# A change to a kernel

A Trainium2 kernel in raw Bass. Each change is traced through the code before it is run; then its result is given, and at the end why.

## The inputs

From the reference program:

~~~python
kernel_name = 'mk_adj_preln_d2_adj_r2_39f15f'
~~~

The reference program's inputs, by name, type and shape:

~~~text
x: float32 [32, 256, 512]
adj: float32 [256, 256]
L0_gnn_wq: float32 [256]
L0_gnn_wk: float32 [256]
L0_gnn_bm: float32 [256]
L1_gnn_W_lang: float32 [512, 512]
L1_gnn_W_grav: float32 [512, 512]
L1_gnn_W_V: float32 [512, 512]
L1_gnn_W_O: float32 [512, 512]
L1_gnn_gate_logit: float32 []
L1_gnn_log_sigma: float32 []
~~~

## The kernel

This version passes the check below. Parts that the changes do not touch are left out, as marked.

~~~python
import concourse.bass as bass
from concourse import mybir
from contextlib import ExitStack
def adjacency_two_layer_kernel(nc: bass.Bass, x, adj, adj_ext, bm, w_lang_t, w_grav_t, w_v, w_o_t,
                               gate_logit, log_sigma, out):
    fp32, fp32r = mybir.dt.float32, mybir.dt.float32r
    ALU = mybir.AluOpType
    ACT = mybir.ActivationFunctionType
    AX = mybir.AxisListType
    B, C, N = x.shape
    PAIRS = B // 2
    CB, NB = C // 128, N // 128
    LN_EPS, TINY = 1e-5, 1e-8
    SLOPE = 0.01
    CE = C + 2
    with ExitStack() as ctx:
        def sb(name, shape, dt=fp32):
            return ctx.enter_context(nc.sbuf_tensor(name, shape, dt))
        def sem(name):
            return ctx.enter_context(nc.semaphore(name))
        wl_hi, wl_lo = sb("wl_hi", [128, NB, N], fp32r), sb("wl_lo", [128, NB, N], fp32r)
        wg_hi, wg_lo = sb("wg_hi", [128, NB, N], fp32r), sb("wg_lo", [128, NB, N], fp32r)
        wov_hi, wov_lo = sb("wov_hi", [128, NB, N], fp32r), sb("wov_lo", [128, NB, N], fp32r)
        ae_hi, ae_lo = sb("ae_hi", [128, CB, CE], fp32r), sb("ae_lo", [128, CB, CE], fp32r)
        adjz = sb("adjz", [128, CB, C])
        bm_rows = sb("bm_rows", [128, C])
        ident = sb("ident", [128, 128])
# ... lines 28 to 32 left out
        h_hi, h_lo = sb("h_hi", [128, CB, N], fp32r), sb("h_lo", [128, CB, N], fp32r)
        hab = sb("hab", [128, 2, C])
        ha_hi, ha_lo = sb("ha_hi", [128, NB, C], fp32r), sb("ha_lo", [128, NB, C], fp32r)
        v_row = sb("v_row", [128, N])
        p_f = sb("p_f", [128, NB, N])
        p_hi, p_lo = sb("p_hi", [128, NB, N], fp32r), sb("p_lo", [128, NB, N], fp32r)
        p_sum = sb("p_sum", [128, N])
        rz_row = sb("rz_row", [128, N])
        x1 = sb("x1", [128, 2, CB, N])
        keep = sb("keep", [128, 2, CB, N])
        h2 = sb("h2", [128, 2, CB, N])
        ht_hi, ht_lo = sb("ht_hi", [128, NB, 2 * C], fp32r), sb("ht_lo", [128, NB, 2 * C], fp32r)
# ... lines 45 to 49 left out
        k_f = sb("k_f", [128, 2, CB, C])
# ... lines 51 to 57 left out
        qk = sb("qk", [128, 2, NB, 2])
# ... lines 59 to 62 left out
        col_a, col_b, col_v = sb("col_a", [128, 2, NB]), sb("col_b", [128, 2, NB]), sb("col_v", [128, 2, NB])
# ... lines 64 to 73 left out
        coef = sb("coef", [128, 2, 2, CB])
        bank = [ctx.enter_context(nc.psum_tensor(f"bank{j}", [128, 512], fp32)) for j in range(8)]
        ae_f = h2[:, 0, :, 0:CE]
        L0_BANK, SUM_BANK, L1_BANK = bank[0:2], bank[2:4], bank[4:8]
        HT_BANK = [L1_BANK[j] for j in (0, 1, 2, 3)]
        ZL_BANK = [L1_BANK[j] for j in (0, 1, 0, 1)]
        KT_BANK = [L1_BANK[j] for j in (2, 3)]
        V_BANK = [L1_BANK[j] for j in (2, 3, 0, 3)]
        GL_BANK = [L1_BANK[j] for j in (1, 2)]
        ZG_BANK = [L1_BANK[j] for j in (3, 0, 1, 2)]
        GG_BANK = [L1_BANK[j] for j in (0, 1)]
        ROW_BANK = [L1_BANK[j] for j in (2, 3)]
# ... lines 86 to 100 left out
        s_hhi = sem("s_hhi")
        s_hlo = sem("s_hlo")
        s_ha = sem("s_ha")
        s_hab = sem("s_hab")
        s_qk = sem("s_qk")
        s_hahi, s_halo = sem("s_hahi"), sem("s_halo")
# ... lines 107 to 112 left out
        s_vrow = sem("s_vrow")
        s_pf = sem("s_pf")
        s_phi, s_plo = sem("s_phi"), sem("s_plo")
        s_part = sem("s_part")
        s_num = sem("s_num")
        s_tt = sem("s_tt")
        s_zsum = sem("s_zsum")
        s_zinv = sem("s_zinv")
        s_rzt = sem("s_rzt")
        s_rz = sem("s_rz")
        s_y = sem("s_y")
        s_x1 = sem("s_x1")
        s_h2 = sem("s_h2")
        s_keep = sem("s_keep")
        s_ht = sem("s_ht")
        s_hthi, s_htlo = sem("s_hthi"), sem("s_htlo")
        s_zl, s_zg = sem("s_zl"), sem("s_zg")
        s_zhi, s_zlo = sem("s_zhi"), sem("s_zlo")
        s_v = sem("s_v")
        s_vhi, s_vlo = sem("s_vhi"), sem("s_vlo")
        s_gl, s_gg = sem("s_gl"), sem("s_gg")
        s_glc, s_ggc = sem("s_glc"), sem("s_ggc")
# ... lines 135 to 138 left out
        s_rows = sem("s_rows")
# ... lines 140 to 145 left out
        s_coef = sem("s_coef")
        s_ks = sem("s_ks")
# ... lines 148 to 153 left out
        def run(eng, step):
            step(-1, False, False, True, True)
            step(0, False, True, True, True)
            with eng.Fori(1, PAIRS - 2) as i:
                step(i, True, True, True, True)
            step(PAIRS - 2, True, True, True, False)
            step(PAIRS - 1, True, True, False, False)
            step(PAIRS, True, False, False, False)
# ... lines 162 to 165 left out
            def load(p, b):
                sp.dma_start(x_in[:, b], x_v[bass.ds(2 * p + b, 1)].rearrange("b p t n -> p (b t) n")
                             ).then_inc(s_xin[b], 16)
            def store(i, b):
                sp.wait_ge(s_out, 4 * i + 2 * b + 2)
                sp.dma_start(out_v[bass.ds(2 * i + b, 1)].rearrange("b p t n -> p (b t) n"), keep[:, b]
                             ).then_inc(s_stored[b], 16)
# ... lines 173 to 187 left out
            def step(i, late, l1, l0, ahead):
                p = i + 1
                for b in range(2):
                    if late:
                        store(i - 1, b)
                    if ahead:
                        sp.wait_ge(s_x1, 2 * p + b + 1)
                        load(p + 1, b)
# ... lines 196 to 209 left out
            def norm_scale(layer, p, b):
                n = 2 * p + b + 1
                j = 2 * layer + b
                pool.wait_ge(s_var[layer], n)
                pool.tensor_tensor(rstd[:, j], var[:, j], minus_half[:], ALU.pow).then_inc(s_rstd[layer], 1)
                pool.wait_ge(s_rstd[layer], n)
                pool.tensor_tensor(nmr[:, j], nmean[:, j], rstd[:, j], ALU.mult).then_inc(s_nmr[layer], 1)
            def h_low(p, b):
                pool.wait_ge(s_hhi, 2 * p + b + 1)
                pool.wait_ge(s_ha, 8 * p + 4 * b)
                pool.tensor_tensor(h_lo[:], h[:], h_hi[:].bitcast(fp32), ALU.subtract).then_inc(s_hlo, 1)
# ... lines 221 to 229 left out
            def mask_scaled(i, b):
                pool.wait_ge(s_rows, 2 * i + b + 1)
                for t in range(CB):
                    last = pool.tensor_tensor(k_f[:, b, t], adjz[:, t], rows[:, b, 0], ALU.mult)
                last.then_inc(s_mrn, 1)
            def inverse_norm(i, b):
                pool.wait_ge(s_sqlm, 2 * i + b + 1)
                pool.tensor_tensor(r_norm[:, b], sq_lm[:, b], minus_half[:], ALU.pow).then_inc(s_rn, 1)
            def step(i, late, l1, l0, ahead):
                p = i + 1
                if late:
                    mask_scaled(i - 1, 0)
                    mask_scaled(i - 1, 1)
                if l0:
                    p_total(p, 0)
                    norm_scale(0, p, 1)
                    h_low(p, 1)
                    norm_scale(1, p, 0)
                if l1:
                    inverse_norm(i, 0)
                    inverse_norm(i, 1)
                if l0:
                    p_total(p, 1)
                if ahead:
                    norm_scale(0, p + 1, 0)
                    h_low(p + 1, 0)
                if l0:
                    norm_scale(1, p, 1)
# ... lines 258 to 261 left out
        def _(act):
            def copy(o, i):
                return act.activation(o, i, ACT.Copy)
# ... lines 265 to 268 left out
            def h_make(p, b):
                n = 2 * p + b
                act.wait_ge(s_xin[b], 16 * p + 16)
                act.wait_ge(s_nmr[0], n + 1)
                act.wait_ge(s_hlo, n)
                for t in range(CB):
                    last = act.activation(h[:, t], x_in[:, b, t], ACT.Relu, scale=rstd[:, b, t:t + 1],
                                          bias=nmr[:, b, t:t + 1])
                last.then_inc(s_h, 1)
                act.wait_ge(s_h, n + 1)
                act.wait_ge(s_ha, 8 * p + 4 * b)
                copy(h_hi[:], h[:]).then_inc(s_hhi, 1)
            def ha_high(p, b, blocks=range(NB)):
                act.wait_ge(s_num, 4 * p + 2 * b)
                for j in blocks:
                    act.wait_ge(s_hab, 8 * p + 4 * b + j + 1)
                    copy(ha_hi[:, j], hab[:, j % 2]).then_inc(s_hahi, 1)
            def columns(p, b):
                act.wait_ge(s_arg, 2 * p + b + 1)
                act.activation(col_v[:, b], k_pos[:, b], ACT.Exp, scale=SLOPE - 1.0)
                act.activation(col_a[:, b], q_less[:, b], ACT.Exp)
                act.activation(col_b[:, b], q_less[:, b], ACT.Exp, scale=SLOPE).then_inc(s_cols, 1)
            def v_rows(p, b):
                act.wait_ge(s_vt, 2 * p + b + 1)
                act.wait_ge(s_pf, 8 * p + 4 * b)
                copy(v_row[:], L0_BANK[1][:]).then_inc(s_vrow, 1)
            def p_high(p, b):
                act.wait_ge(s_num, 4 * p + 2 * b)
                for j in range(NB):
                    act.wait_ge(s_pf, 8 * p + 4 * b + j + 1)
                    copy(p_hi[:, j], p_f[:, j]).then_inc(s_phi, 1)
            def rz_rows(p, b):
                act.wait_ge(s_rzt, 2 * p + b + 1)
                act.wait_ge(s_y, 4 * p + 2 * b)
                copy(rz_row[:], L0_BANK[1][:]).then_inc(s_rz, 1)
            def h2_make(p, b):
                act.wait_ge(s_nmr[1], 2 * p + b + 1)
                act.wait_ge(s_x1, 2 * p + b + 1)
                act.wait_ge(s_ht, 4 * p)
                for t in range(CB):
                    last = act.activation(h2[:, b, t], x1[:, b, t], ACT.Relu, scale=rstd[:, 2 + b, t:t + 1],
                                          bias=nmr[:, 2 + b, t:t + 1])
                last.then_inc(s_h2, 1)
            def ht_high(i, blocks):
                for f in blocks:
                    act.wait_ge(s_ht, 4 * i + f + 1)
                    act.wait_ge(s_v, 4 * i)
                    act.wait_ge(s_zg, 4 * i)
                    copy(ht_hi[:, :, f * 128:(f + 1) * 128],
                         HT_BANK[f][:].rearrange("p (t n) -> p t n", t=NB)).then_inc(s_hthi, 1)
            def z_high(i, kind, e, s_z, psum):
                act.wait_ge(s_z, 4 * i + e + 1)
                if kind == 0:
                    act.wait_ge(s_gg, 2 * i)
                else:
                    act.wait_ge(s_gl, 2 * i + 2)
                copy(z_hi[:, e], psum[:]).then_inc(s_zhi, 1)
            def v_high(i, f, late):
                act.wait_ge(s_v, 4 * i + f + 1)
                if late:
                    act.wait_ge(s_kv, 4 * i - 2 + f // 2 * 2)
                copy(v_hi[:, f], V_BANK[f][:]).then_inc(s_vhi, 1)
            def gram_copy(i, b, g, psum, s_g, s_copied):
                act.wait_ge(s_g, 2 * i + b + 1)
                act.wait_ge(s_k, 4 * i)
                copy(g[:, b].rearrange("p t n -> p (t n)"), psum[:]).then_inc(s_copied, 1)
            def kt_high(i, b):
                act.wait_ge(s_kt, 2 * i + b + 1)
                act.wait_ge(s_kv, 4 * i)
                copy(kt_hi[:, b].rearrange("p t n -> p (t n)"), KT_BANK[b][:]).then_inc(s_kthi, 1)
            def row_copy(i, b):
                act.wait_ge(s_bc, 2 * i + b + 1)
                act.wait_ge(s_mrn, 2 * i)
                act.wait_ge(s_dist, 2 * i)
                copy(rows[:, b].rearrange("p t n -> p (t n)"), ROW_BANK[b][:]).then_inc(s_rows, 1)
            def exponentials(i, b):
                act.wait_ge(s_dist, 2 * i + b + 1)
                act.wait_ge(s_csq, 2 * i + b + 1)
                act.wait_ge(s_gate, 7)
                for t in range(CB):
                    act.activation(g_g[:, b, t], g_g[:, b, t], ACT.Exp, scale=sig[:, 4:5],
                                   bias=c_sq[:, b, t:t + 1]).then_inc(s_exp, 1)
            def keep_copy(i, b):
                act.wait_ge(s_x1, 2 * i + b + 1)
                act.wait_ge(s_stored[b], 16 * i)
                copy(keep[:, b], x1[:, b]).then_inc(s_keep, 1)
            def step(i, late, l1, l0, ahead):
                p = i + 1
                if l0:
                    ha_high(p, 0, (0, 1))
                if l1:
                    ht_high(i, (0, 1))
                if late:
                    row_copy(i - 1, 0)
                    row_copy(i - 1, 1)
                if l0:
                    ha_high(p, 0, (2,))
                if l1:
                    ht_high(i, (2, 3))
                if l0:
                    ha_high(p, 0, (3,))
                if late:
                    exponentials(i - 1, 0)
                if l1:
                    z_high(i, 0, 0, s_zl, ZL_BANK[0])
                if l0:
                    columns(p, 0)
                if late:
                    exponentials(i - 1, 1)
                if l1:
                    z_high(i, 0, 1, s_zl, ZL_BANK[1])
                    z_high(i, 0, 2, s_zl, ZL_BANK[2])
                if l0:
                    v_rows(p, 0)
                if late:
                    kt_high(i - 1, 0)
                if l0:
                    p_high(p, 0)
                if l1:
                    z_high(i, 0, 3, s_zl, ZL_BANK[3])
                    v_high(i, 0, late)
                if l0:
                    h_make(p, 1)
                if late:
                    kt_high(i - 1, 1)
# ... lines 394 to 396 left out
                if l0:
                    rz_rows(p, 0)
                if l0:
                    ha_high(p, 1)
                if l1:
                    v_high(i, 2, late)
                if l0:
# ... lines 404 to 412 left out
                if l1:
                    z_high(i, 1, 0, s_zg, ZG_BANK[0])
                if l0:
                    p_high(p, 1)
                if l1:
                    z_high(i, 1, 1, s_zg, ZG_BANK[1])
                    keep_copy(i, 1)
# ... lines 420 to 447 left out
        def _(pe):
            def three(o, a_hi, a_lo, b_hi, b_lo, first, last):
                pe.matmul(o, a_hi, b_hi, start=first, stop=False)
                pe.matmul(o, a_hi, b_lo, start=False, stop=False)
                return pe.matmul(o, a_lo, b_hi, start=False, stop=last)
            def column_to_row(o, col):
                return pe.transpose(o, col.to_broadcast([128, 128]), ident[:])
            def adj_h(p, b, blocks=range(NB)):
                pe.wait_ge(s_hlo, 2 * p + b + 1)
                pe.wait_ge(s_hhi, 2 * p + b + 1)
                for j in blocks:
                    if j == 0:
                        pe.wait_ge(s_zsum, 2 * p + b)
                    elif j == 1:
                        pe.wait_ge(s_rz, 2 * p + b)
                    else:
                        pe.wait_ge(s_hab, 8 * p + 4 * b + j - 1)
                        pe.wait_ge(s_qk, 8 * p + 4 * b + j - 1)
                    for t in range(CB):
                        m = slice(j * 128, (j + 1) * 128)
                        mm = three(L0_BANK[j % 2][:, 0:CE], h_hi[:, t, m], h_lo[:, t, m],
                                   ae_hi[:, t], ae_lo[:, t], t == 0, t == CB - 1)
                    mm.then_inc(s_ha, 1)
            def q_row(p, b):
                pe.wait_ge(s_qtop, 2 * p + b + 1)
                column_to_row(L0_BANK[0][:, 0:128], q_top[:, b:b + 1]).then_inc(s_qt, 1)
            def v_to_row(p, b):
                pe.wait_ge(s_cols, 2 * p + b + 1)
                for j in range(NB):
                    mm = column_to_row(L0_BANK[1][:, j * 128:(j + 1) * 128], col_v[:, b, j:j + 1])
                mm.then_inc(s_vt, 1)
# ... lines 479 to 492 left out
            def total(p, b):
                pe.wait_ge(s_part, 6 * p + 3 * b + 3)
                pe.wait_ge(s_qmax, 2 * p + b + 1)
                for j in range(NB):
                    mm = pe.transpose(L0_BANK[0][:, j * 128:(j + 1) * 128], p_sum[:, j * 128:(j + 1) * 128], ident[:])
                mm.then_inc(s_tt, 1)
            def rz_to_row(p, b):
                pe.wait_ge(s_zinv, 2 * p + b + 1)
                pe.wait_ge(s_vrow, 2 * p + b + 1)
                for j in range(NB):
                    mm = column_to_row(L0_BANK[1][:, j * 128:(j + 1) * 128], z_inv[:, b, j:j + 1])
                mm.then_inc(s_rzt, 1)
            def h2_transpose(i, blocks):
                for f in blocks:
                    b, t = divmod(f, CB)
                    pe.wait_ge(s_h2, 2 * i + b + 1)
                    pe.wait_ge(s_ggc if f < 2 else s_rows, 2 * i)
                    for d in range(NB):
                        mm = pe.transpose(HT_BANK[f][:, d * 128:(d + 1) * 128],
                                          h2[:, b, t, d * 128:(d + 1) * 128], ident[:])
                    mm.then_inc(s_ht, 1)
            def z_block(e, hi, lo, psum, s_z):
                m = slice(e * 128, (e + 1) * 128)
                for d in range(NB):
                    mm = three(psum[:], hi[:, d, m], lo[:, d, m], ht_hi[:, d], ht_lo[:, d], d == 0, d == NB - 1)
                mm.then_inc(s_z, 1)
            def v_block(f):
                m = slice(f * 128, (f + 1) * 128)
                for d in range(NB):
                    mm = three(V_BANK[f][:], ht_hi[:, d, m], ht_lo[:, d, m], wov_hi[:, d], wov_lo[:, d],
                               d == 0, d == NB - 1)
                mm.then_inc(s_v, 1)
# ... lines 525 to 533 left out
            def rows_of(i, b):
                pe.wait_ge(s_rn, 2 * i + b + 1)
                pe.wait_ge(s_sqg, 4 * i + 2 * b + 2)
                pe.wait_ge(s_vlo, 4 * i + 4)
                for t in range(CB):
                    column_to_row(ROW_BANK[b][:, t * 128:(t + 1) * 128], r_norm[:, b, t:t + 1])
                    mm = column_to_row(ROW_BANK[b][:, C + t * 128:C + (t + 1) * 128], sq_g[:, b, t:t + 1])
                mm.then_inc(s_bc, 1)
            def k_transpose(i, b):
                pe.wait_ge(s_k, 4 * i + 2 * b + 2)
                for mb in range(CB):
                    for t in range(CB):
                        mm = pe.transpose(KT_BANK[b][:, mb * C + t * 128:mb * C + (t + 1) * 128],
                                          k_f[:, b, t, mb * 128:(mb + 1) * 128], ident[:])
                mm.then_inc(s_kt, 1)
# ... lines 549 to 558 left out
            def step(i, late, l1, l0, ahead):
                p = i + 1
                if l0:
                    adj_h(p, 0, (0, 1))
                if l1:
                    h2_transpose(i, (0, 1))
                if late:
                    rows_of(i - 1, 0)
                    rows_of(i - 1, 1)
                if l0:
                    adj_h(p, 0, (2,))
                if l1:
                    h2_transpose(i, (2, 3))
                if l0:
                    adj_h(p, 0, (3,))
                if l1:
                    pe.wait_ge(s_htlo, 4 * i + 4)
                    z_block(0, wl_hi, wl_lo, ZL_BANK[0], s_zl)
                if l0:
# ... lines 578 to 605 left out
                    v_block(1)
                if l0:
                    rz_to_row(p, 0)
                    adj_h(p, 1)
                if late:
                    if not l0:
                        pe.wait_ge(s_out, 4 * i - 2)
# ... lines 613 to 659 left out
        def _(dve):
            def minus_hi(o, f, hi):
                return dve.tensor_tensor(o, f, hi.bitcast(fp32), ALU.subtract)
            def stats(layer, src, p, b):
# ... lines 664 to 682 left out
                                  ).then_inc(s_mv[layer], 1)
                dve.wait_ge(s_mv[layer], 2 * n + 2)
                dve.tensor_tensor(var[:, j], mv[:, j, 3], mv[:, j, 4], ALU.add).then_inc(s_var[layer], 1)
            def ha_drain(p, b, blocks=range(NB)):
                def low(j):
                    n = 8 * p + 4 * b + j + 1
                    dve.wait_ge(s_hahi, n)
                    minus_hi(ha_lo[:, j], hab[:, j % 2], ha_hi[:, j]).then_inc(s_halo, 1)
                for j in blocks:
                    n = 8 * p + 4 * b + j + 1
                    dve.wait_ge(s_ha, n)
                    if j >= 2:
                        dve.wait_ge(s_halo, n - 2)
                    dve.tensor_tensor(hab[:, j % 2], L0_BANK[j % 2][:, 0:C], bm_rows[:], ALU.add).then_inc(s_hab, 1)
                    dve.tensor_copy(qk[:, b, j], L0_BANK[j % 2][:, C:CE]).then_inc(s_qk, 1)
                    if j > blocks[0]:
                        low(j - 1)
                low(blocks[-1])
                if blocks[-1] < NB - 1:
                    return
                dve.wait_ge(s_qk, 8 * p + 4 * b + 4)
                dve.tensor_reduce(q_top[:, b:b + 1], qk[:, b, :, 0], AX.X, ALU.max).then_inc(s_qtop, 1)
            def arguments(p, b):
                n = 2 * p + b + 1
                dve.wait_ge(s_qt, n)
                dve.tensor_reduce(q_max[:, b:b + 1], L0_BANK[0][:, 0:128], AX.X, ALU.max).then_inc(s_qmax, 1)
                dve.wait_ge(s_qmax, n)
                dve.tensor_scalar(q_less[:, b], qk[:, b, :, 0], q_max[:, b:b + 1], None, ALU.subtract)
                dve.tensor_scalar(k_pos[:, b], qk[:, b, :, 1], q_max[:, b:b + 1], 0.0, ALU.add, ALU.max
                                  ).then_inc(s_arg, 1)
            def p_make(p, b):
                dve.wait_ge(s_vrow, 2 * p + b + 1)
                dve.wait_ge(s_phi, 8 * p + 4 * b)
                dve.wait_ge(s_plo, 8 * p + 4 * b)
                dve.wait_ge(s_part, 6 * p + 3 * b)
                for j in range(NB):
                    dve.tensor_scalar(p_f[:, j], v_row[:], col_b[:, b, j:j + 1], col_a[:, b, j:j + 1],
                                      ALU.mult, ALU.max).then_inc(s_pf, 1)
            def p_low(p, b):
                dve.wait_ge(s_num, 4 * p + 2 * b)
                for j in range(NB):
                    dve.wait_ge(s_phi, 8 * p + 4 * b + j + 1)
                    minus_hi(p_lo[:, j], p_f[:, j], p_hi[:, j]).then_inc(s_plo, 1)
            def z_column(p, b):
                n = 2 * p + b + 1
                dve.wait_ge(s_tt, n)
                dve.tensor_reduce(z_sum[:, b], L0_BANK[0][:].rearrange("p (t n) -> p t n", t=NB), AX.X, ALU.add
                                  ).then_inc(s_zsum, 1)
                dve.wait_ge(s_zsum, n)
                dve.reciprocal(z_inv[:, b], z_sum[:, b]).then_inc(s_zinv, 1)
            def residual(p, b, l1):
                n = 2 * p + b
                dve.wait_ge(s_rz, n + 1)
                if l1:
                    dve.wait_ge(s_keep, n - 1)
                for o in range(CB):
                    dve.wait_ge(s_num, 2 * n + o + 1)
                    dve.scalar_tensor_tensor(out=x1[:, b, o], in0=SUM_BANK[o][:], scalar=0.0, in1=rz_row[:],
                                             op0=ALU.max, op1=ALU.mult).then_inc(s_y, 1)
                dve.wait_ge(s_y, 2 * n + 2)
                dve.tensor_tensor(x1[:, b], x1[:, b], x_in[:, b], ALU.add).then_inc(s_x1, 1)
            def ht_low(i, blocks):
                for f in blocks:
                    dve.wait_ge(s_hthi, 4 * i + f + 1)
                    m = slice(f * 128, (f + 1) * 128)
                    minus_hi(ht_lo[:, :, m], HT_BANK[f][:].rearrange("p (t n) -> p t n", t=NB),
                             ht_hi[:, :, m]).then_inc(s_htlo, 1)
            def z_low(i, kind, e, psum):
                dve.wait_ge(s_zhi, 8 * i + 4 * kind + e + 1)
                minus_hi(z_lo[:, e], psum[:], z_hi[:, e]).then_inc(s_zlo, 1)
            def v_low(i, f):
                dve.wait_ge(s_vhi, 4 * i + f + 1)
                minus_hi(v_lo[:, f], V_BANK[f][:], v_hi[:, f]).then_inc(s_vlo, 1)
# ... lines 756 to 765 left out
            def guard(i, b):
                dve.wait_ge(s_sql, 4 * i + 2 * b + 2)
                dve.tensor_scalar(sq_lm[:, b], sq_l[:, b], TINY * TINY, None, ALU.max).then_inc(s_sqlm, 1)
            def kernels_raw(i, b):
                dve.wait_ge(s_mrn, 2 * i + b + 1)
                for t in range(CB):
                    dve.scalar_tensor_tensor(out=k_f[:, b, t], in0=g_l[:, b, t], scalar=0.0, in1=k_f[:, b, t],
                                             op0=ALU.max, op1=ALU.mult,
                                             accum_out=deg[:, b, 0, t:t + 1]).then_inc(s_kl, 1)
            def distances(i, b):
                dve.wait_ge(s_rows, 2 * i + b + 1)
                dve.wait_ge(s_sqg, 4 * i + 2 * b + 2)
                for t in range(CB):
                    last = dve.scalar_tensor_tensor(out=g_g[:, b, t], in0=g_g[:, b, t], scalar=-2.0,
                                                    in1=rows[:, b, 1], op0=ALU.mult, op1=ALU.add)
                last.then_inc(s_dist, 1)
                dve.tensor_scalar(c_sq[:, b], sq_g[:, b], sig[:, 4:5], None, ALU.mult).then_inc(s_csq, 1)
            def kernels(i, b):
                n = 4 * i + 2 * b
                for t in range(CB):
                    dve.wait_ge(s_exp, n + t + 1)
                    dve.scalar_tensor_tensor(out=g_g[:, b, t], in0=g_g[:, b, t], scalar=1.0, in1=adjz[:, t],
                                             op0=ALU.min, op1=ALU.mult,
                                             accum_out=deg[:, b, 1, t:t + 1]).then_inc(s_kg, 1)
                dve.wait_ge(s_kl, n + 2)
                dve.wait_ge(s_kg, n + 2)
                dve.tensor_tensor(deg2[:, b, 0], deg[:, b, 0], r_norm[:, b], ALU.mult)
                dve.tensor_copy(deg2[:, b, 1], deg[:, b, 1]).then_inc(s_deg, 1)
                dve.wait_ge(s_deg, 6 * i + 3 * b + 1)
                dve.tensor_scalar(deg3[:, b], deg2[:, b], TINY, None, ALU.max).then_inc(s_deg, 1)
                dve.wait_ge(s_deg, 6 * i + 3 * b + 2)
                dve.reciprocal(deg_inv[:, b], deg3[:, b]).then_inc(s_deg, 1)
                dve.wait_ge(s_deg, 6 * i + 3 * b + 3)
                dve.scalar_tensor_tensor(out=coef[:, b, 0], in0=deg_inv[:, b, 0], scalar=gate[:, 3:4],
                                         in1=r_norm[:, b], op0=ALU.mult, op1=ALU.mult)
                dve.tensor_scalar(coef[:, b, 1], deg_inv[:, b, 1], gate[:, 4:5], None, ALU.mult
                                  ).then_inc(s_coef, 1)
                dve.wait_ge(s_coef, 2 * i + b + 1)
                for t in range(CB):
                    dve.tensor_scalar(k_f[:, b, t], k_f[:, b, t], coef[:, b, 0, t:t + 1], None, ALU.mult
                                      ).then_inc(s_ks, 1)
                for t in range(CB):
                    dve.wait_ge(s_ks, n + t + 1)
                    dve.scalar_tensor_tensor(out=k_f[:, b, t], in0=g_g[:, b, t], scalar=coef[:, b, 1, t:t + 1],
                                             in1=k_f[:, b, t], op0=ALU.mult, op1=ALU.add).then_inc(s_k, 1)
            def kt_low(i, b):
                dve.wait_ge(s_kthi, 2 * i + b + 1)
                minus_hi(kt_lo[:, b].rearrange("p t n -> p (t n)"), KT_BANK[b][:],
                         kt_hi[:, b].rearrange("p t n -> p (t n)")).then_inc(s_ktlo, 1)
            def output(i, b):
                dve.wait_ge(s_keep, 2 * i + b + 1)
                for t in range(CB):
                    dve.wait_ge(s_kv, 4 * i + 2 * b + t + 1)
                    dve.tensor_tensor(keep[:, b, t], SUM_BANK[t][:], keep[:, b, t], ALU.add).then_inc(s_out, 1)
            def step(i, late, l1, l0, ahead):
                p = i + 1
                if l0:
                    ha_drain(p, 0, (0, 1))
                if l1:
                    ht_low(i, (0, 1))
                if l0:
                    ha_drain(p, 0, (2,))
                if l1:
                    ht_low(i, (2, 3))
                if l0:
                    ha_drain(p, 0, (3,))
                if late:
                    distances(i - 1, 0)
                    kernels_raw(i - 1, 0)
                if l1:
                    z_low(i, 0, 0, ZL_BANK[0])
                if l0:
                    arguments(p, 0)
                if late:
                    kernels(i - 1, 0)
                    distances(i - 1, 1)
                    kernels_raw(i - 1, 1)
                if l1:
                    z_low(i, 0, 1, ZL_BANK[1])
                    z_low(i, 0, 2, ZL_BANK[2])
                if l0:
                    p_make(p, 0)
                if late:
                    kt_low(i - 1, 0)
                if l0:
                    p_low(p, 0)
                if l1:
                    z_low(i, 0, 3, ZL_BANK[3])
                if late:
                    output(i - 1, 0)
                    kernels(i - 1, 1)
                if l1:
                    v_low(i, 0)
                if l0:
# ... lines 860 to 864 left out
                if l1:
                    v_low(i, 1)
                if l0:
                    residual(p, 0, l1)
                    ha_drain(p, 1)
                if late:
                    output(i - 1, 1)
                if l1:
# ... lines 873 to 882 left out
                    guard(i, 1)
                    z_low(i, 1, 0, ZG_BANK[0])
                if l0:
                    p_make(p, 1)
                    p_low(p, 1)
                if l1:
                    z_low(i, 1, 1, ZG_BANK[1])
                if ahead:
# ... lines 891 to 895 left out
                if l1:
                    z_low(i, 1, 3, ZG_BANK[3])
                if l0:
                    residual(p, 1, l1)
                if l1:
                    v_low(i, 3)
                if l0:
# ... lines 903 to 933 left out
def kernel(x, adj, L0_gnn_wq, L0_gnn_wk, L0_gnn_bm, L1_gnn_W_lang, L1_gnn_W_grav, L1_gnn_W_V, L1_gnn_W_O,
# ... lines 935 to 952 left out
    args = [nc.dram_tensor(f"{n}_dram", a.shape, mybir.dt.from_np(a.dtype), kind="ExternalInput").ap()
            for n, a in arrays.items()]
    out = nc.dram_tensor("out_dram", x.shape, mybir.dt.from_np(np.dtype("float32")), kind="ExternalOutput").ap()
# ... lines 956 to 959 left out
~~~

## The check

Each version is built for the chip and then run in the instruction-level simulator with its race detector on. The run must end, and the outputs must be finite and agree with the reference within bounds. A version can fail by a data race, a semaphore race, a deadlock, NaN or inf, wrong values, a read of memory that it has not written, or a refusal by the build. The simulator fills memory that was never written with NaN and refuses most reads of bytes that still belong to an earlier tile.

## Change 1, to the kernel above

~~~diff
--- before.py
+++ after.py
@@ -278,11 +278,10 @@
                 act.wait_ge(s_h, n + 1)
                 act.wait_ge(s_ha, 8 * p + 4 * b)
                 copy(h_hi[:], h[:]).then_inc(s_hhi, 1)
-            def ha_high(p, b, blocks=range(NB)):
+            def ha_high(p, b, j):
                 act.wait_ge(s_num, 4 * p + 2 * b)
-                for j in blocks:
-                    act.wait_ge(s_hab, 8 * p + 4 * b + j + 1)
-                    copy(ha_hi[:, j], hab[:, j % 2]).then_inc(s_hahi, 1)
+                act.wait_ge(s_hab, 8 * p + 4 * b + j + 1)
+                copy(ha_hi[:, j], hab[:, j % 2]).then_inc(s_hahi, 1)
             def columns(p, b):
                 act.wait_ge(s_arg, 2 * p + b + 1)
                 act.activation(col_v[:, b], k_pos[:, b], ACT.Exp, scale=SLOPE - 1.0)
@@ -292,11 +291,10 @@
                 act.wait_ge(s_vt, 2 * p + b + 1)
                 act.wait_ge(s_pf, 8 * p + 4 * b)
                 copy(v_row[:], L0_BANK[1][:]).then_inc(s_vrow, 1)
-            def p_high(p, b):
+            def p_high(p, b, j):
                 act.wait_ge(s_num, 4 * p + 2 * b)
-                for j in range(NB):
-                    act.wait_ge(s_pf, 8 * p + 4 * b + j + 1)
-                    copy(p_hi[:, j], p_f[:, j]).then_inc(s_phi, 1)
+                act.wait_ge(s_pf, 8 * p + 4 * b + j + 1)
+                copy(p_hi[:, j], p_f[:, j]).then_inc(s_phi, 1)
             def rz_rows(p, b):
                 act.wait_ge(s_rzt, 2 * p + b + 1)
                 act.wait_ge(s_y, 4 * p + 2 * b)
@@ -309,13 +307,12 @@
                     last = act.activation(h2[:, b, t], x1[:, b, t], ACT.Relu, scale=rstd[:, 2 + b, t:t + 1],
                                           bias=nmr[:, 2 + b, t:t + 1])
                 last.then_inc(s_h2, 1)
-            def ht_high(i, blocks):
-                for f in blocks:
-                    act.wait_ge(s_ht, 4 * i + f + 1)
-                    act.wait_ge(s_v, 4 * i)
-                    act.wait_ge(s_zg, 4 * i)
-                    copy(ht_hi[:, :, f * 128:(f + 1) * 128],
-                         HT_BANK[f][:].rearrange("p (t n) -> p t n", t=NB)).then_inc(s_hthi, 1)
+            def ht_high(i, f):
+                act.wait_ge(s_ht, 4 * i + f + 1)
+                act.wait_ge(s_v, 4 * i)
+                act.wait_ge(s_zg, 4 * i)
+                copy(ht_hi[:, :, f * 128:(f + 1) * 128],
+                     HT_BANK[f][:].rearrange("p (t n) -> p t n", t=NB)).then_inc(s_hthi, 1)
             def z_high(i, kind, e, s_z, psum):
                 act.wait_ge(s_z, 4 * i + e + 1)
                 if kind == 0:
@@ -348,6 +345,11 @@
                 for t in range(CB):
                     act.activation(g_g[:, b, t], g_g[:, b, t], ACT.Exp, scale=sig[:, 4:5],
                                    bias=c_sq[:, b, t:t + 1]).then_inc(s_exp, 1)
+            def k_scaled(i, b):
+                act.wait_ge(s_coef, 2 * i + b + 1)
+                for t in range(CB):
+                    act.activation(k_f[:, b, t], k_f[:, b, t], ACT.Copy, scale=coef[:, b, 0, t:t + 1]
+                                   ).then_inc(s_ks, 1)
             def keep_copy(i, b):
                 act.wait_ge(s_x1, 2 * i + b + 1)
                 act.wait_ge(s_stored[b], 16 * i)
@@ -355,18 +357,21 @@
             def step(i, late, l1, l0, ahead):
                 p = i + 1
                 if l0:
-                    ha_high(p, 0, (0, 1))
-                if l1:
-                    ht_high(i, (0, 1))
+                    ha_high(p, 0, 0)
+                    ha_high(p, 0, 1)
+                if l1:
+                    ht_high(i, 0)
+                    ht_high(i, 1)
                 if late:
                     row_copy(i - 1, 0)
                     row_copy(i - 1, 1)
                 if l0:
-                    ha_high(p, 0, (2,))
-                if l1:
-                    ht_high(i, (2, 3))
-                if l0:
-                    ha_high(p, 0, (3,))
+                    ha_high(p, 0, 2)
+                if l1:
+                    ht_high(i, 2)
+                    ht_high(i, 3)
+                if l0:
+                    ha_high(p, 0, 3)
                 if late:
                     exponentials(i - 1, 0)
                 if l1:
@@ -374,6 +379,7 @@
                 if l0:
                     columns(p, 0)
                 if late:
+                    k_scaled(i - 1, 0)
                     exponentials(i - 1, 1)
                 if l1:
                     z_high(i, 0, 1, s_zl, ZL_BANK[1])
@@ -383,10 +389,15 @@
                 if late:
                     kt_high(i - 1, 0)
                 if l0:
-                    p_high(p, 0)
+                    p_high(p, 0, 0)
+                    p_high(p, 0, 1)
+                    p_high(p, 0, 2)
+                    p_high(p, 0, 3)
                 if l1:
                     z_high(i, 0, 3, s_zl, ZL_BANK[3])
                     v_high(i, 0, late)
+                if late:
+                    k_scaled(i - 1, 1)
                 if l0:
                     h_make(p, 1)
                 if late:
@@ -397,7 +408,10 @@
                 if l0:
                     rz_rows(p, 0)
                 if l0:
-                    ha_high(p, 1)
+                    ha_high(p, 1, 0)
+                    ha_high(p, 1, 1)
+                    ha_high(p, 1, 2)
+                    ha_high(p, 1, 3)
                 if l1:
                     v_high(i, 2, late)
                 if l0:
@@ -413,7 +427,10 @@
                 if l1:
                     z_high(i, 1, 0, s_zg, ZG_BANK[0])
                 if l0:
-                    p_high(p, 1)
+                    p_high(p, 1, 0)
+                    p_high(p, 1, 1)
+                    p_high(p, 1, 2)
+                    p_high(p, 1, 3)
                 if l1:
                     z_high(i, 1, 1, s_zg, ZG_BANK[1])
                     keep_copy(i, 1)
@@ -452,22 +469,22 @@
                 return pe.matmul(o, a_lo, b_hi, start=False, stop=last)
             def column_to_row(o, col):
                 return pe.transpose(o, col.to_broadcast([128, 128]), ident[:])
-            def adj_h(p, b, blocks=range(NB)):
-                pe.wait_ge(s_hlo, 2 * p + b + 1)
-                pe.wait_ge(s_hhi, 2 * p + b + 1)
-                for j in blocks:
-                    if j == 0:
-                        pe.wait_ge(s_zsum, 2 * p + b)
-                    elif j == 1:
-                        pe.wait_ge(s_rz, 2 * p + b)
-                    else:
-                        pe.wait_ge(s_hab, 8 * p + 4 * b + j - 1)
-                        pe.wait_ge(s_qk, 8 * p + 4 * b + j - 1)
-                    for t in range(CB):
-                        m = slice(j * 128, (j + 1) * 128)
-                        mm = three(L0_BANK[j % 2][:, 0:CE], h_hi[:, t, m], h_lo[:, t, m],
-                                   ae_hi[:, t], ae_lo[:, t], t == 0, t == CB - 1)
-                    mm.then_inc(s_ha, 1)
+            def adj_h(p, b, j):
+                if j == 0:
+                    pe.wait_ge(s_hlo, 2 * p + b + 1)
+                    pe.wait_ge(s_hhi, 2 * p + b + 1)
+                if j == 0:
+                    pe.wait_ge(s_zsum, 2 * p + b)
+                elif j == 1:
+                    pe.wait_ge(s_rz, 2 * p + b)
+                else:
+                    pe.wait_ge(s_hab, 8 * p + 4 * b + j - 1)
+                    pe.wait_ge(s_qk, 8 * p + 4 * b + j - 1)
+                for t in range(CB):
+                    m = slice(j * 128, (j + 1) * 128)
+                    mm = three(L0_BANK[j % 2][:, 0:CE], h_hi[:, t, m], h_lo[:, t, m],
+                               ae_hi[:, t], ae_lo[:, t], t == 0, t == CB - 1)
+                mm.then_inc(s_ha, 1)
             def q_row(p, b):
                 pe.wait_ge(s_qtop, 2 * p + b + 1)
                 column_to_row(L0_BANK[0][:, 0:128], q_top[:, b:b + 1]).then_inc(s_qt, 1)
@@ -502,15 +519,14 @@
                 for j in range(NB):
                     mm = column_to_row(L0_BANK[1][:, j * 128:(j + 1) * 128], z_inv[:, b, j:j + 1])
                 mm.then_inc(s_rzt, 1)
-            def h2_transpose(i, blocks):
-                for f in blocks:
-                    b, t = divmod(f, CB)
-                    pe.wait_ge(s_h2, 2 * i + b + 1)
-                    pe.wait_ge(s_ggc if f < 2 else s_rows, 2 * i)
-                    for d in range(NB):
-                        mm = pe.transpose(HT_BANK[f][:, d * 128:(d + 1) * 128],
-                                          h2[:, b, t, d * 128:(d + 1) * 128], ident[:])
-                    mm.then_inc(s_ht, 1)
+            def h2_transpose(i, f):
+                b, t = divmod(f, CB)
+                pe.wait_ge(s_h2, 2 * i + b + 1)
+                pe.wait_ge(s_ggc if f < 2 else s_rows, 2 * i)
+                for d in range(NB):
+                    mm = pe.transpose(HT_BANK[f][:, d * 128:(d + 1) * 128],
+                                      h2[:, b, t, d * 128:(d + 1) * 128], ident[:])
+                mm.then_inc(s_ht, 1)
             def z_block(e, hi, lo, psum, s_z):
                 m = slice(e * 128, (e + 1) * 128)
                 for d in range(NB):
@@ -559,18 +575,21 @@
             def step(i, late, l1, l0, ahead):
                 p = i + 1
                 if l0:
-                    adj_h(p, 0, (0, 1))
-                if l1:
-                    h2_transpose(i, (0, 1))
+                    adj_h(p, 0, 0)
+                    adj_h(p, 0, 1)
+                if l1:
+                    h2_transpose(i, 0)
+                    h2_transpose(i, 1)
                 if late:
                     rows_of(i - 1, 0)
                     rows_of(i - 1, 1)
                 if l0:
-                    adj_h(p, 0, (2,))
-                if l1:
-                    h2_transpose(i, (2, 3))
-                if l0:
-                    adj_h(p, 0, (3,))
+                    adj_h(p, 0, 2)
+                if l1:
+                    h2_transpose(i, 2)
+                    h2_transpose(i, 3)
+                if l0:
+                    adj_h(p, 0, 3)
                 if l1:
                     pe.wait_ge(s_htlo, 4 * i + 4)
                     z_block(0, wl_hi, wl_lo, ZL_BANK[0], s_zl)
@@ -606,7 +625,10 @@
                     v_block(1)
                 if l0:
                     rz_to_row(p, 0)
-                    adj_h(p, 1)
+                    adj_h(p, 1, 0)
+                    adj_h(p, 1, 1)
+                    adj_h(p, 1, 2)
+                    adj_h(p, 1, 3)
                 if late:
                     if not l0:
                         pe.wait_ge(s_out, 4 * i - 2)
@@ -683,23 +705,17 @@
                                   ).then_inc(s_mv[layer], 1)
                 dve.wait_ge(s_mv[layer], 2 * n + 2)
                 dve.tensor_tensor(var[:, j], mv[:, j, 3], mv[:, j, 4], ALU.add).then_inc(s_var[layer], 1)
-            def ha_drain(p, b, blocks=range(NB)):
-                def low(j):
-                    n = 8 * p + 4 * b + j + 1
-                    dve.wait_ge(s_hahi, n)
-                    minus_hi(ha_lo[:, j], hab[:, j % 2], ha_hi[:, j]).then_inc(s_halo, 1)
-                for j in blocks:
-                    n = 8 * p + 4 * b + j + 1
-                    dve.wait_ge(s_ha, n)
-                    if j >= 2:
-                        dve.wait_ge(s_halo, n - 2)
-                    dve.tensor_tensor(hab[:, j % 2], L0_BANK[j % 2][:, 0:C], bm_rows[:], ALU.add).then_inc(s_hab, 1)
-                    dve.tensor_copy(qk[:, b, j], L0_BANK[j % 2][:, C:CE]).then_inc(s_qk, 1)
-                    if j > blocks[0]:
-                        low(j - 1)
-                low(blocks[-1])
-                if blocks[-1] < NB - 1:
-                    return
+            def ha_take(p, b, j):
+                n = 8 * p + 4 * b + j + 1
+                dve.wait_ge(s_ha, n)
+                if j >= 2:
+                    dve.wait_ge(s_halo, n - 2)
+                dve.tensor_tensor(hab[:, j % 2], L0_BANK[j % 2][:, 0:C], bm_rows[:], ALU.add).then_inc(s_hab, 1)
+                dve.tensor_copy(qk[:, b, j], L0_BANK[j % 2][:, C:CE]).then_inc(s_qk, 1)
+            def ha_low(p, b, j):
+                dve.wait_ge(s_hahi, 8 * p + 4 * b + j + 1)
+                minus_hi(ha_lo[:, j], hab[:, j % 2], ha_hi[:, j]).then_inc(s_halo, 1)
+            def q_tops(p, b):
                 dve.wait_ge(s_qk, 8 * p + 4 * b + 4)
                 dve.tensor_reduce(q_top[:, b:b + 1], qk[:, b, :, 0], AX.X, ALU.max).then_inc(s_qtop, 1)
             def arguments(p, b):
@@ -710,19 +726,18 @@
                 dve.tensor_scalar(q_less[:, b], qk[:, b, :, 0], q_max[:, b:b + 1], None, ALU.subtract)
                 dve.tensor_scalar(k_pos[:, b], qk[:, b, :, 1], q_max[:, b:b + 1], 0.0, ALU.add, ALU.max
                                   ).then_inc(s_arg, 1)
-            def p_make(p, b):
-                dve.wait_ge(s_vrow, 2 * p + b + 1)
-                dve.wait_ge(s_phi, 8 * p + 4 * b)
-                dve.wait_ge(s_plo, 8 * p + 4 * b)
-                dve.wait_ge(s_part, 6 * p + 3 * b)
-                for j in range(NB):
-                    dve.tensor_scalar(p_f[:, j], v_row[:], col_b[:, b, j:j + 1], col_a[:, b, j:j + 1],
-                                      ALU.mult, ALU.max).then_inc(s_pf, 1)
-            def p_low(p, b):
+            def p_make(p, b, j):
+                if j == 0:
+                    dve.wait_ge(s_vrow, 2 * p + b + 1)
+                    dve.wait_ge(s_phi, 8 * p + 4 * b)
+                    dve.wait_ge(s_plo, 8 * p + 4 * b)
+                    dve.wait_ge(s_part, 6 * p + 3 * b)
+                dve.tensor_scalar(p_f[:, j], v_row[:], col_b[:, b, j:j + 1], col_a[:, b, j:j + 1],
+                                  ALU.mult, ALU.max).then_inc(s_pf, 1)
+            def p_low(p, b, j):
                 dve.wait_ge(s_num, 4 * p + 2 * b)
-                for j in range(NB):
-                    dve.wait_ge(s_phi, 8 * p + 4 * b + j + 1)
-                    minus_hi(p_lo[:, j], p_f[:, j], p_hi[:, j]).then_inc(s_plo, 1)
+                dve.wait_ge(s_phi, 8 * p + 4 * b + j + 1)
+                minus_hi(p_lo[:, j], p_f[:, j], p_hi[:, j]).then_inc(s_plo, 1)
             def z_column(p, b):
                 n = 2 * p + b + 1
                 dve.wait_ge(s_tt, n)
@@ -730,23 +745,23 @@
                                   ).then_inc(s_zsum, 1)
                 dve.wait_ge(s_zsum, n)
                 dve.reciprocal(z_inv[:, b], z_sum[:, b]).then_inc(s_zinv, 1)
-            def residual(p, b, l1):
+            def relu_over_z(p, b, o, l1):
                 n = 2 * p + b
                 dve.wait_ge(s_rz, n + 1)
                 if l1:
                     dve.wait_ge(s_keep, n - 1)
-                for o in range(CB):
-                    dve.wait_ge(s_num, 2 * n + o + 1)
-                    dve.scalar_tensor_tensor(out=x1[:, b, o], in0=SUM_BANK[o][:], scalar=0.0, in1=rz_row[:],
-                                             op0=ALU.max, op1=ALU.mult).then_inc(s_y, 1)
+                dve.wait_ge(s_num, 2 * n + o + 1)
+                dve.scalar_tensor_tensor(out=x1[:, b, o], in0=SUM_BANK[o][:], scalar=0.0, in1=rz_row[:],
+                                         op0=ALU.max, op1=ALU.mult).then_inc(s_y, 1)
+            def residual(p, b):
+                n = 2 * p + b
                 dve.wait_ge(s_y, 2 * n + 2)
                 dve.tensor_tensor(x1[:, b], x1[:, b], x_in[:, b], ALU.add).then_inc(s_x1, 1)
-            def ht_low(i, blocks):
-                for f in blocks:
-                    dve.wait_ge(s_hthi, 4 * i + f + 1)
-                    m = slice(f * 128, (f + 1) * 128)
-                    minus_hi(ht_lo[:, :, m], HT_BANK[f][:].rearrange("p (t n) -> p t n", t=NB),
-                             ht_hi[:, :, m]).then_inc(s_htlo, 1)
+            def ht_low(i, f):
+                dve.wait_ge(s_hthi, 4 * i + f + 1)
+                m = slice(f * 128, (f + 1) * 128)
+                minus_hi(ht_lo[:, :, m], HT_BANK[f][:].rearrange("p (t n) -> p t n", t=NB),
+                         ht_hi[:, :, m]).then_inc(s_htlo, 1)
             def z_low(i, kind, e, psum):
                 dve.wait_ge(s_zhi, 8 * i + 4 * kind + e + 1)
                 minus_hi(z_lo[:, e], psum[:], z_hi[:, e]).then_inc(s_zlo, 1)
@@ -780,13 +795,15 @@
                                                     in1=rows[:, b, 1], op0=ALU.mult, op1=ALU.add)
                 last.then_inc(s_dist, 1)
                 dve.tensor_scalar(c_sq[:, b], sq_g[:, b], sig[:, 4:5], None, ALU.mult).then_inc(s_csq, 1)
-            def kernels(i, b):
+            def kernels_masked(i, b):
                 n = 4 * i + 2 * b
                 for t in range(CB):
                     dve.wait_ge(s_exp, n + t + 1)
                     dve.scalar_tensor_tensor(out=g_g[:, b, t], in0=g_g[:, b, t], scalar=1.0, in1=adjz[:, t],
                                              op0=ALU.min, op1=ALU.mult,
                                              accum_out=deg[:, b, 1, t:t + 1]).then_inc(s_kg, 1)
+            def coefficients(i, b):
+                n = 4 * i + 2 * b
                 dve.wait_ge(s_kl, n + 2)
                 dve.wait_ge(s_kg, n + 2)
                 dve.tensor_tensor(deg2[:, b, 0], deg[:, b, 0], r_norm[:, b], ALU.mult)
@@ -800,10 +817,8 @@
                                          in1=r_norm[:, b], op0=ALU.mult, op1=ALU.mult)
                 dve.tensor_scalar(coef[:, b, 1], deg_inv[:, b, 1], gate[:, 4:5], None, ALU.mult
                                   ).then_inc(s_coef, 1)
-                dve.wait_ge(s_coef, 2 * i + b + 1)
-                for t in range(CB):
-                    dve.tensor_scalar(k_f[:, b, t], k_f[:, b, t], coef[:, b, 0, t:t + 1], None, ALU.mult
-                                      ).then_inc(s_ks, 1)
+            def k_sum(i, b):
+                n = 4 * i + 2 * b
                 for t in range(CB):
                     dve.wait_ge(s_ks, n + t + 1)
                     dve.scalar_tensor_tensor(out=k_f[:, b, t], in0=g_g[:, b, t], scalar=coef[:, b, 1, t:t + 1],
@@ -820,15 +835,23 @@
             def step(i, late, l1, l0, ahead):
                 p = i + 1
                 if l0:
-                    ha_drain(p, 0, (0, 1))
-                if l1:
-                    ht_low(i, (0, 1))
-                if l0:
-                    ha_drain(p, 0, (2,))
-                if l1:
-                    ht_low(i, (2, 3))
-                if l0:
-                    ha_drain(p, 0, (3,))
+                    ha_take(p, 0, 0)
+                    ha_take(p, 0, 1)
+                    ha_low(p, 0, 0)
+                    ha_low(p, 0, 1)
+                if l1:
+                    ht_low(i, 0)
+                    ht_low(i, 1)
+                if l0:
+                    ha_take(p, 0, 2)
+                    ha_low(p, 0, 2)
+                if l1:
+                    ht_low(i, 2)
+                    ht_low(i, 3)
+                if l0:
+                    ha_take(p, 0, 3)
+                    ha_low(p, 0, 3)
+                    q_tops(p, 0)
                 if late:
                     distances(i - 1, 0)
                     kernels_raw(i - 1, 0)
@@ -837,23 +860,33 @@
                 if l0:
                     arguments(p, 0)
                 if late:
-                    kernels(i - 1, 0)
+                    kernels_masked(i - 1, 0)
+                    coefficients(i - 1, 0)
+                    k_sum(i - 1, 0)
                     distances(i - 1, 1)
                     kernels_raw(i - 1, 1)
                 if l1:
                     z_low(i, 0, 1, ZL_BANK[1])
                     z_low(i, 0, 2, ZL_BANK[2])
                 if l0:
-                    p_make(p, 0)
+                    p_make(p, 0, 0)
+                    p_make(p, 0, 1)
+                    p_make(p, 0, 2)
+                    p_make(p, 0, 3)
                 if late:
                     kt_low(i - 1, 0)
                 if l0:
-                    p_low(p, 0)
+                    p_low(p, 0, 0)
+                    p_low(p, 0, 1)
+                    p_low(p, 0, 2)
+                    p_low(p, 0, 3)
                 if l1:
                     z_low(i, 0, 3, ZL_BANK[3])
                 if late:
                     output(i - 1, 0)
-                    kernels(i - 1, 1)
+                    kernels_masked(i - 1, 1)
+                    coefficients(i - 1, 1)
+                    k_sum(i - 1, 1)
                 if l1:
                     v_low(i, 0)
                 if l0:
@@ -865,8 +898,18 @@
                 if l1:
                     v_low(i, 1)
                 if l0:
-                    residual(p, 0, l1)
-                    ha_drain(p, 1)
+                    relu_over_z(p, 0, 0, l1)
+                    relu_over_z(p, 0, 1, l1)
+                    residual(p, 0)
+                    ha_take(p, 1, 0)
+                    ha_take(p, 1, 1)
+                    ha_low(p, 1, 0)
+                    ha_take(p, 1, 2)
+                    ha_low(p, 1, 1)
+                    ha_take(p, 1, 3)
+                    ha_low(p, 1, 2)
+                    ha_low(p, 1, 3)
+                    q_tops(p, 1)
                 if late:
                     output(i - 1, 1)
                 if l1:
@@ -883,8 +926,14 @@
                     guard(i, 1)
                     z_low(i, 1, 0, ZG_BANK[0])
                 if l0:
-                    p_make(p, 1)
-                    p_low(p, 1)
+                    p_make(p, 1, 0)
+                    p_make(p, 1, 1)
+                    p_make(p, 1, 2)
+                    p_make(p, 1, 3)
+                    p_low(p, 1, 0)
+                    p_low(p, 1, 1)
+                    p_low(p, 1, 2)
+                    p_low(p, 1, 3)
                 if l1:
                     z_low(i, 1, 1, ZG_BANK[1])
                 if ahead:
@@ -896,7 +945,9 @@
                 if l1:
                     z_low(i, 1, 3, ZG_BANK[3])
                 if l0:
-                    residual(p, 1, l1)
+                    relu_over_z(p, 1, 0, l1)
+                    relu_over_z(p, 1, 1, l1)
+                    residual(p, 1)
                 if l1:
                     v_low(i, 3)
                 if l0:
~~~

### Trace

**Step 1. The hunks in order.**
- `ha_high`, `p_high` and `ht_high` on ACT take one block each. They touch `ha_hi`, `p_hi`, `ht_hi`, `s_hahi`, `s_phi`, `s_hthi`.
- New `k_scaled` on ACT: waits `s_coef`, reads and writes `k_f[:, b, t]`, reads `coef[:, b, 0]`, increments `s_ks`.
- The ACT `step` unrolls its calls, puts `k_scaled(i - 1, 0)` between `columns` and `exponentials(i - 1, 1)`, and puts `k_scaled(i - 1, 1)` after `v_high(i, 0, late)` and before `h_make(p, 1)`.
- PE: `adj_h` and `h2_transpose` take one block; the `s_hlo` and `s_hhi` waits stay only at `j == 0`.
- DVE: `ha_drain` becomes `ha_take`, `ha_low`, `q_tops`. `p_make`, `p_low`, `ht_low` take one block. `residual` splits off `relu_over_z`. `kernels` becomes `kernels_masked`, `coefficients`, `k_sum`, without the multiply and without the `s_coef` wait.
- The DVE `step` is unrolled to match.

**Step 2. ACT splits.** Does the order or a wait change? `ha_high(p, 0, 0)`, `ha_high(p, 0, 1)` wait `s_hab` at 8p+1 and 8p+2, as the loop did, and repeat the monotone `s_num` wait. For `b = 1` the four calls wait 8p+5 to 8p+8. `p_high` does the same on `s_pf`; `ht_high` keeps its three waits per `f`. The instruction order is identical.

**Step 3. PE splits.** Are blocks 1 to 3 of `adj_h` unguarded? For p = 0, b = 0, block 0 waits `s_hlo >= 1`, `s_hhi >= 1`; block 1 follows in the PE stream, and a passed wait stays passed because nothing printed clears these semaphores. Bank reuse keeps its guards: block 2 waits `s_hab` and `s_qk` at 8p+4b+1, block 3 at 8p+4b+2. `h2_transpose` has `divmod(f, CB)` and both waits unchanged.

**Step 4. `ha_drain` by hand.** The old call with (0, 1) issued take 0, take 1, low 0, low 1. The new calls do that. Old (2,) gave take 2, low 2; old (3,) gave take 3, low 3, then the reduction, now `q_tops`. The full range gave take 0, take 1, low 0, take 2, low 1, take 3, low 2, low 3. The new `b = 1` list is the same sequence. Take 2 waits `s_halo >= n - 2`, which is base+1, supplied by low 0 already issued; take 3 waits base+2, supplied by low 1. `hab[:, j % 2]` is therefore not overwritten before its `minus_hi`.

**Step 5. `p_make`, `p_low`, `relu_over_z`.** `p_make` keeps the four waits at `j == 0`, and the later blocks follow in DVE order. `p_low` repeats `s_num`. `relu_over_z` waits `s_num >= 2n + o + 1` for o = 0, 1, as before, and `residual` waits `s_y >= 2n + 2` before the add.

**Step 6. Legality of the new instruction.** `act.activation(k_f[...], k_f[...], ACT.Copy, scale=coef[:, b, 0, t:t + 1])` has fp32 SBUF operands of [128, C] and a [128, 1] scale. ScalarE takes a per-partition pointer for scale, and the Trainium skill's ScalarE activation page lists copy among the functions in every table set, so no table is missing beside Exp. The bias is the default. The product is the one DVE computed; Copy adds no nonlinearity.

**Step 7. Are the inputs of `k_scaled` complete?** `k_f` holds pool's mask, then `kernels_raw`, which increments `s_kl`. `coefficients` waits `s_kl >= n + 2` before `deg2`, and only afterwards comes the `s_coef` increment. So `s_coef >= 2i + b + 1` carries both `k_f` writes to ACT. `coef[:, b, 0]` is written by the instruction just ahead of the one that increments. VectorE is a strict FIFO, and a held-back pipeline lets an instruction complete only after its predecessor, so the increment covers it; `q_less` reaches `columns` through `s_arg` by the same construction.

**Step 8. Does `k_sum` lose something with the removed `s_coef` wait?** It reads `coef[:, b, 1]`, made by DVE itself under `s_coef`. The wait `dve.wait_ge(s_ks, n + t + 1)` is met only by ACT after ACT's own `s_coef` wait, so completion of `coef` precedes it. `g_g` is covered by `s_kg >= n + 2` in `coefficients`. For i = 0: b = 0 waits 1, 2; b = 1 waits 3, 4. For i = 1: 5 to 8. ACT supplies exactly two per call, in order, and no printed DVE increment of `s_ks` remains, so one engine increments it.

**Step 9. Overwrites in the next pair.** Could pool's `mask_scaled` hit `k_f` while ACT still uses it? It waits `s_rows`, which `row_copy` raises later in the ACT stream than both `k_scaled` calls of the previous pair. Could DVE rewrite `coef` early? `k_sum` already waited for both ACT reads through `s_ks`. Both close.

**Step 10. Cycle at `b = 0`.** ACT reaches `k_scaled(i-1, 0)` after `exponentials(i-1, 0)`, `z_high(i, 0, 0)`, `columns(p, 0)`. DVE issues `arguments(p, 0)` ahead of `kernels_masked(i-1, 0)`, so `columns` is served. Of ACT's `exponentials`, `coefficients` needs only that earlier Exp. `k_sum` then unblocks `distances(i-1, 1)`, which feeds `exponentials(i-1, 1)`, placed after `k_scaled(0)` on ACT. No cycle.

**Step 11. Cycle at `b = 1`.** ACT must first pass `v_high(i, 0, late)`: `s_v >= 4i + 1` and `s_kv >= 4i - 2`. DVE reaches `coefficients(i-1, 1)` after `z_low(i, 0, 3)` and `output(i-1, 0)`, which needs the same `s_kv` values. The `s_kv` side thus gates both already. The `s_v` side is new: if PE waits for `k_transpose(i-1, 1)` (`s_k >= 4(i-1) + 4`) before `v_block(0)`, then `k_sum(1)`, `k_scaled(1)`, `v_high(0)` and `v_block(0)` would form a ring. The PE order between the z blocks and `v_block(1)` is left out (lines 578 to 605). The banks do not force that ring: `V_BANK[0]` is bank 2, shared with `KT_BANK[0]`, while `KT_BANK[1]` shares bank 3 with `V_BANK[1]`. The printed ACT order also has `v_high(0)` ahead of `kt_high(i-1, 1)`. So the printed lines contain no ring.

**Step 12. The delayed `h_make(p, 1)`.** It now follows `k_scaled(i-1, 1)`. Its first consumers are pool's `h_low(p, 1)` and PE's `adj_h(p, 1, 0)`; the latter is issued after `v_block(1)`. Pool's work needed for `kernels_raw(i-1, 1)`, `mask_scaled`, opens pool's step, ahead of `h_low`. Nothing printed on the way to `s_coef` needs `h`. In the last steps, without `l0` or `l1`, `k_scaled` meets only late work.

**Step 13. Weighing.** The splits preserve instruction order. The riskiest new access is ACT's in-place update of `k_f`, closed by `act.wait_ge(s_coef, 2 * i + b + 1)` on the way in and `dve.wait_ge(s_ks, n + t + 1)` on the way out. The remaining doubt is the unseen PE order of step 11, which would give a deadlock. The forecast is a pass.

Verdict before the run: it passes the check (chance of passing: 79 in 100).

### Result

The version passed the check.

## Why change 1 passed

A near version deadlocked:

~~~text
DeadlockException: Deadlock detected!
simulate(): machine quiescent with 15 timeline(s) still parked — deadlock:
  Core 0: DVE waits for ACT, ACT waits for DVE.
  The program has branches, so an instruction said to be still to come may never run.
  Core 0: DVE is stuck at I-4053 (TensorScalarPtr, kernel.py:824): s_ks (Sem185) is 0 and must be >= 1. ACT I-796 (Activation, kernel.py:351) would add 1, but comes 3 instructions after I-792, where ACT is stuck; 15 more instructions would add to it.
[cut]
~~~

From that version to this one:

~~~diff
--- before.py
+++ after.py
@@ -380,6 +380,6 @@
                     columns(p, 0)
                 if late:
+                    k_scaled(i - 1, 0)
                     exponentials(i - 1, 1)
-                    k_scaled(i - 1, 0)
                 if l1:
                     z_high(i, 0, 1, s_zl, ZL_BANK[1])
~~~

The multiply by `coef[:, b, 0]` moved from DVE to ACT, so DVE and ACT now hand `k_f` of pair `i - 1` back and forth. DVE's order is `coefficients(i - 1, 0)`, `k_sum(i - 1, 0)`, `distances(i - 1, 1)`. `k_sum` waits `s_ks`, which only `k_scaled` raises. `exponentials(i - 1, 1)` waits `s_dist`, which `distances(i - 1, 1)` raises. Both queues issue in program order, so the code decides the rule: `k_scaled(i - 1, 0)` must stand ahead of `exponentials(i - 1, 1)` on ACT, and here it does. It needs only `s_coef`, which rests on the Exp results of `exponentials(i - 1, 0)`, already issued.

The near version swaps those two calls. Its message shows DVE parked on `s_ks` at 0, needing at least 1, while ACT's increment I-796 comes 3 instructions after I-792, where ACT is stuck. The part of the message shown does not name I-792's wait, but it says that ACT waits for DVE; by the code it is likely the `s_dist` wait of `exponentials(i - 1, 1)`. That closes the ring: `k_sum`, `k_scaled`, `exponentials`, `distances`, `k_sum`.

The data side holds through `act.wait_ge(s_coef, 2 * i + b + 1)` before ACT touches `k_f` and `dve.wait_ge(s_ks, n + t + 1)` before DVE reads it.

The trace in hindsight. The forecast was right. Step 10 decided it: it found that `k_sum` unblocks `distances(i-1, 1)` and that `exponentials(i-1, 1)` is "placed after `k_scaled(0)` on ACT", the exact order the near version reverses. Recounted, the steps that bear on the result hold, with two slips. In step 11 "bank 2" and "bank 3" are `L1_BANK[2]` and `L1_BANK[3]`, that is `bank[6]` and `bank[7]`; the sharing it names is right. The last sentence of step 12 holds only for `step(PAIRS, True, False, False, False)`: `step(PAIRS - 1, True, True, False, False)` still has `l1` work around `k_scaled`.

Step 7 rests partly on a guess: the claim that "a held-back pipeline lets an instruction complete only after its predecessor" is not stated in the Trainium skill, which gives VectorE a strict FIFO. The simulator reported no race on `coef`; the chip is not thereby settled. Step 11 rests on PE order that is left out. The pass settles that no ring through `v_high(i, 0, late)` occurred in this run. Likewise, the pass shows that no ring through the later `h_make(p, 1)` of step 12 occurred in this run.

To carry over. When work moves from one in-order engine to another inside a two-item chain, list what each queue issues between the handoffs, and check that the moved step stands ahead of any wait that its consumer's engine can satisfy only after consuming it.
